# A change to a kernel

A Trainium2 kernel in raw Bass. Each change is traced through the code before it is run; then its result is given, and at the end why.

## The inputs

From the reference program:

~~~python
kernel_name = 'mk_macaron_d1_jaxref_r8_d4f7f5'
_drawn_inputs = setup_inputs
def setup_inputs(seed: int=0):
    np.random.seed(seed)
    _w = jnp.asarray
    def _L0_attn_setup():
        import jax, jax.numpy as jnp
        import numpy as np
        import math
        N_HEADS = 16
        def _rope_cache(seq_len, head_dim, dtype):
            half = head_dim // 2
            inv_freq = 1.0 / 10000.0 ** (jnp.arange(half, dtype=jnp.float32) / half)
            t = jnp.arange(seq_len, dtype=jnp.float32)
            freqs = jnp.einsum('t,f->tf', t, inv_freq)
            cos = jnp.repeat(jnp.cos(freqs), 2, axis=-1).astype(dtype)
            sin = jnp.repeat(jnp.sin(freqs), 2, axis=-1).astype(dtype)
            return (cos, sin)
        def _rotate_half(x):
            x1 = x[..., ::2]
            x2 = x[..., 1::2]
            return jnp.stack((-x2, x1), axis=-1).reshape(x.shape)
        key = jax.random.key(seed)
        ks = jax.random.split(key, 5)
        B, T, D = (2, 256, 256)
        s = 1.0 / math.sqrt(D)
        return {'x': jax.random.normal(ks[0], (B, T, D), dtype=jnp.float32), 'Wq': jax.random.normal(ks[1], (D, D), dtype=jnp.float32) * s, 'Wk': jax.random.normal(ks[2], (D, D), dtype=jnp.float32) * s, 'Wv': jax.random.normal(ks[3], (D, D), dtype=jnp.float32) * s, 'Wo': jax.random.normal(ks[4], (D, D), dtype=jnp.float32) * s}
    _L0_attn_in = _L0_attn_setup()
    def _L0_ffn_setup():
        import jax, jax.numpy as jnp
        import numpy as np
        HIDDEN = 256
        INTER = 704
        B, S = (2, 256)
        def _ternary(key, shape):
            return jax.random.randint(key, shape, -1, 2).astype(jnp.float32)
        key = jax.random.key(seed)
        ks = jax.random.split(key, 7)
        x = jax.random.normal(ks[0], (B, S, HIDDEN), dtype=jnp.float32)
        gate_w = _ternary(ks[1], (INTER, HIDDEN))
        up_w = _ternary(ks[2], (INTER, HIDDEN))
        down_w = _ternary(ks[3], (HIDDEN, INTER))
        gate_s = jax.random.uniform(ks[4], (INTER,), minval=0.01, maxval=0.1, dtype=jnp.float32)
        up_s = jax.random.uniform(ks[5], (INTER,), minval=0.01, maxval=0.1, dtype=jnp.float32)
        down_s = jax.random.uniform(ks[6], (HIDDEN,), minval=0.01, maxval=0.1, dtype=jnp.float32)
        return {'x': x, 'gate_w': gate_w, 'up_w': up_w, 'down_w': down_w, 'gate_s': gate_s, 'up_s': up_s, 'down_s': down_s}
    _L0_ffn_in = _L0_ffn_setup()
    _d = {'L0_attn_x': _L0_attn_in['x'], 'L0_attn_Wq': _L0_attn_in['Wq'], 'L0_attn_Wk': _L0_attn_in['Wk'], 'L0_attn_Wv': _L0_attn_in['Wv'], 'L0_attn_Wo': _L0_attn_in['Wo'], 'L0_ffn_gate_w': _L0_ffn_in['gate_w'], 'L0_ffn_up_w': _L0_ffn_in['up_w'], 'L0_ffn_down_w': _L0_ffn_in['down_w'], 'L0_ffn_gate_s': _L0_ffn_in['gate_s'], 'L0_ffn_up_s': _L0_ffn_in['up_s'], 'L0_ffn_down_s': _L0_ffn_in['down_s']}
    _x0 = _d['L0_attn_x']
    _d['L0_attn_x'] = jax.random.normal(jax.random.fold_in(jax.random.key(seed), 1), (4, 1024, 256), dtype=_x0.dtype)
    del _x0
    return _d
def setup_inputs(seed=0):
    import zlib
    import numpy as np
    out = dict(_drawn_inputs(seed))
    spreads = {}
    factors = {}
    for name, (base, spread) in spreads.items():
        noise = np.random.default_rng([zlib.crc32(name.encode()), seed]).standard_normal(out[name].shape)
        drawn = base * np.exp(spread * noise) if base else spread * noise
        out[name] = jnp.asarray(drawn.astype(out[name].dtype))
    for name, factor in factors.items():
        out[name] = (out[name] * factor).astype(out[name].dtype)
    return out
~~~

## The kernel

This version passes the check below. Parts that the changes do not touch are left out, as marked.

~~~python
from contextlib import ExitStack
import numpy as np
import concourse.bass as bass
from concourse import mybir
from concourse.alu_op_type import AluOpType as ALU
F32 = mybir.dt.float32
F32R = mybir.dt.float32r
BF16 = mybir.dt.bfloat16
ACT = mybir.ActivationFunctionType
AX = mybir.AxisListType.X
P = 128
B, T, D = 4, 1024, 256
H, HD = 16, 16
INTER = 704
NT = B * T // P
BT = T // P
NI = 6
GUW = 2 * INTER
NG = 4
LAG = 1
# ... lines 21 to 31 left out
    def wait(self, *toks):
        for tok in toks:
            if tok is None:
                continue
            sem, val = tok
            if self.seen.get(sem, 0) < val:
                self.seen[sem] = val
                self.ops.append((None, sem, val))
    def do(self, fn, sem=None, by=1, general=False):
        self.ops.append((fn, sem, by) if not general else (fn, sem, by, True))
        if sem is not None:
            sem.n += by
            return (sem, sem.n)
        return None
    def mark(self):
        return len(self.ops)
# ... lines 48 to 58 left out
class Ring:
    def __init__(self, bufs):
        self.bufs = bufs
        self.free = [[] for _ in bufs]
        self.at = -1
    def take(self):
        self.at = (self.at + 1) % len(self.bufs)
        return self.at, self.bufs[self.at], self.free[self.at]
def macaron(nc, x_in, wgu, wd, wqkv, wo, gsc, usc, dsc, ident_in, cos_in, sin_in, strip_in, out):
    ctx = ExitStack()
    with ctx:
        mem_base = 16512
        cursor = [mem_base]
        def place(name, shape, dt=F32, at=None):
            size = int(np.prod(shape[1:])) * (2 if dt == BF16 else 4)
            off = cursor[0] if at is None else at
            t = nc.alloc_sbuf_tensor_at(name, list(shape), dt, offset=off)
            if at is None:
                cursor[0] = (off + size + 31) // 32 * 32
                assert cursor[0] <= 229344, (name, cursor[0])
            return t
        sems = {}
        def sem(name):
            if name not in sems:
                sems[name] = Sem(ctx.enter_context(nc.semaphore(name)))
            return sems[name]
        PE, DVE, ACTE, POOL, SP = Queue(), Queue(), Queue(), Queue(), Queue()
        tn, ve, sc, gp = nc.tensor, nc.vector, nc.scalar, nc.gpsimd
        psum = ctx.enter_context(nc.psum_tensor("psum", [P, 8, 512], F32))
        X = place("X", [P, NT, D])
        IDT = place("IDT", [P, P])
# ... lines 90 to 92 left out
        DS = place("DS", [P, D])
        GS = place("GS", [P, NI])
        US = place("US", [P, NI])
# ... lines 96 to 98 left out
        FS = place("FS", [1, 1])
        FLAG = place("FLAG", [1, 2], mybir.dt.int32)
        WQH = place("WQH", [P, 2, 768], F32R)
# ... lines 102 to 108 stand in the diff
            toks = [(s, s.n) for s in sems.values() if s.n]
            for q in (PE, DVE, ACTE, POOL, SP):
                q.wait(*toks)
        def load(name, dst, src):
            return SP.do(lambda: nc.sync.dma_start(dst, src), sem(name), 16)
# ... lines 114 to 117 left out
        def banks(*ids):
            r = Ring([psum[:, i, :] for i in ids])
            r.free = [psfree[i] for i in ids]
            return r
        def release(free, *toks):
            free[:] = [t for t in toks if t is not None]
        def layernorm_stats(tiles, ST, MV, VE, RS, free, tag):
            n = len(tiles)
            DVE.wait(*free)
            for i, t in enumerate(tiles):
                DVE.wait(xtok[t])
                a = DVE.do(lambda i=i, t=t: ve.bn_stats(ST[:, i, :], X[:, t, :]), sem("dve_bn" + tag))
            DVE.wait(a)
            for i in range(n):
                a = DVE.do(lambda i=i: ve.bn_aggr(MV[:, i, :], ST[:, i, :]), sem("dve_bn" + tag))
            DVE.wait(a)
            v = DVE.do(lambda: ve.tensor_scalar(VE[:, 0:n], MV[:, 0:n, 1], EPS, None, ALU.add), sem("dve_var" + tag))
            POOL.wait(v, nh_tok)
            return POOL.do(lambda: gp.tensor_tensor(RS[:, 0:n], VE[:, 0:n], NH[:, 0:n], ALU.pow), sem("pool_rstd" + tag))
        def normalise(i, t, XN, MV, RS, rstd, tag):
            DVE.wait(rstd)
            return DVE.do(lambda: ve.tensor_scalar(XN[:, i, :], X[:, t, :], MV[:, i, 0:1], RS[:, i:i + 1],
# ... lines 140 to 151 stand in the diff
            d = DVE.do(lambda: ve.tensor_scalar(FL[:, 2:4], FL[:, 0:2], 0.0, None, ALU.not_equal), sem("dve_flag"))
            PE.wait(d, nh_tok)
            bank, free = psum[:, 6, :], psfree[6]
            PE.wait(*free)
            t = PE.do(lambda: tn.matmul(bank[0:1, 0:2], ONE[:, 0:1], FL[:, 2:4], start=True, stop=True), sem("pe_flag"))
            DVE.wait(t)
            d = DVE.do(lambda: ve.tensor_reduce(out=FS[0:1, 0:1], in_=bank[0:1, 0:2], axis=AX, op=ALU.add), sem("dve_flag"))
            release(free, d)
            DVE.wait(d)
# ... lines 161 to 228 stand in the diff
            hl_tok, hh_tok = {}, {}
            st_free = []
            xn_tok = {}
            rstd = {}
            def ln_stats(c):
# ... lines 234 to 246 stand in the diff
                        PE.wait(xn_tok[c, i])
                        tok = PE.do(lambda kt=kt, i=i, bank=bank: tn.transpose(
# ... lines 249 to 267 stand in the diff
                return tok
            def gate_up(c, i):
                _, gb, gfree = gu.take()
                gt = up_matmuls(c, 2 * P * i, gb, gfree)
                if i < 5:
                    _, ub, ufree = gu.take()
                    ut = up_matmuls(c, 2 * P * i + P, ub, ufree)
                    gp_, up_ = slice(0, P), slice(0, P)
                else:
                    ub, ut = gb, gt
# ... lines 278 to 297 stand in the diff
                if i == 5:
                    gu_tok[c] = ut
            def down(c, pr):
                _, bank, free = dn.take()
                PE.wait(*free)
                for tt in range(2):
# ... lines 304 to 311 stand in the diff
                                start=(n == 0), stop=(n == 17)), sem("pe_dn" + tag) if last else None,
                                general=w is WDL)
# ... lines 314 to 320 stand in the diff
                release(free, d)
                t = 4 * c + 2 * pr
                POOL.wait(d, xn_tok[c, 3])
                a = POOL.do(lambda: gp.tensor_tensor(X[:, t:t + 2, :], X[:, t:t + 2, :], t2[:, :, :], ALU.add),
                            sem("pool_x" + tag))
                release(tfree, a)
                xtok[t] = xtok[t + 1] = a
# ... lines 328 to 410 stand in the diff
            np_free, nm_free = {0: [], 1: []}, {0: [], 1: []}
            nm_dma = {}
            def qkv_steps(b, pr):
                t0 = BT * b + 2 * pr
                tiles = [t0, t0 + 1]
                s = {}
                def stats():
                    s["rstd"] = layernorm_stats(tiles, ST, MV, VE, RS, st_free, "_a")
# ... lines 419 to 428 stand in the diff
                    PE.wait(*free)
                    tok = product(bank, i, 0, 512, k, hi, lo, WQH, WQL, wq_tok)
                    t = 2 * pr + i
                    DVE.wait(tok, tab, *t1_free)
# ... lines 433 to 439 stand in the diff
                    for g in range(NG):
                        POOL.wait(*r_read.get(NG * b + g - 6, []))
                    POOL.wait(d)
# ... lines 443 to 449 stand in the diff
                                dst[:, :, :, e0], v1[:, :, :, e0], v2[:, :, :, e1], ALU.add), sem("pool_r"))
                    release(t1_free, r)
                    r_tok[b, pr] = r
                def val():
                    k, hi, lo, lfree = s["lh"]
                    _, bank, free = misc.take()
                    PE.wait(*free)
# ... lines 457 to 463 stand in the diff
                    release(free, v_tok[b])
                return [stats, norm, turn, lambda: qk(0), lambda: qk(1), val]
            def lhs_parts(src, ready, done):
                _, bank, free = misc.take()
                k, _, lfree = lh.take()
                PE.wait(ready, *free)
# ... lines 470 to 477 left out
                ACTE.wait(tok, *lfree)
                hi = ACTE.do(lambda: sc.activation(LH[k][:, :, :, :], b4, ACT.Copy), sem("act_lh"))
# ... lines 480 to 484 left out
            def product(dst, i, col, n, k, hi, lo, wh, wl, wtok):
                m = 0
                PE.wait(*wtok)
                for kt in range(2):
                    for x, w, need in ((LH, wh, hi), (LL, wh, lo), (LH, wl, hi)):
                        PE.wait(need)
# ... lines 491 to 495 left out
            def stack_steps(gr, half):
                b, g = divmod(gr, NG)
                s = {}
                GH, GL, g_read = GH2[half], GL2[half], g_free[half]
                def turn():
                    _, bank, free = misc.take()
                    PE.wait(r_tok[b, 2 * half], r_tok[b, 2 * half + 1], *free)
                    for i in range(4):
                        src = R[gr % 6][:, 4 * half + i, :, :].rearrange("p a n -> p (a n)")
                        tok = PE.do(lambda i=i, src=src: tn.transpose(bank[:, i * P:(i + 1) * P], src, IDT[:, :]),
                                    sem("pe_zT") if i == 3 else None)
                    r_read.setdefault(gr, []).append(tok)
                    ACTE.wait(tok, *g_read)
                    hi = ACTE.do(lambda: sc.activation(GH[:, :], bank, ACT.Copy), sem("act_gh"))
                    DVE.wait(hi, *g_read)
                    lo = DVE.do(lambda: ve.tensor_tensor(GL[:, :], bank, f32(GH[:, :]), ALU.subtract), sem("dve_gl"))
                    release(free, lo)
                    s["parts"] = hi, lo
                def move():
# ... lines 515 to 517 left out
                    for slot, (qs, ks) in enumerate(((GH, GH), (GH, GL), (GL, GH))):
                        for p in range(2):
                            o = 32 * slot
                            todo.append((q[o:o + 32, p, n], qs[32 * p:32 * p + 32, :]))
                            for hh in range(2):
                                i, o = 64 + 32 * p + 16 * hh, 32 * slot + 16 * hh
                                todo.append((k[o:o + 16, p, hh, n], ks[i:i + 16, :]))
# ... lines 525 to 531 stand in the diff
                    release(g_read, *toks)
                    qk_tok[gr, half] = toks
                return [turn, move]
            g_free = [[], []]
            def max_steps(gr):
                q, k = Q[gr % 2], K[gr % 2]
                np_, nm = NP[gr % 2], NM[gr % 2]
                def score(t, ch, h):
                    c2 = t // 4
                    p, hh = divmod(h, 2)
                    n = 512 if ch < c2 else (t % 4 + 1) * P
                    nn = max(n, 256)
                    _, bank, free = sm.take()
                    PE.wait(*qk_tok[gr, ch], *qk_tok[gr, c2], *free)
# ... lines 546 to 553 left out
                    else:
                        DVE.wait(tab)
# ... lines 556 to 605 left out
            def units(gr):
                return [(gr, c2, j) for c2 in range(2) for j in range(4 * c2 + 4)]
            def expo_steps(u):
# ... lines 609 to 616 left out
                def head(h):
                    p, hh = divmod(h, 2)
                    _, bank, free = st.take()
                    PE.wait(nm_dma[gr, c2], *qk_tok[gr, c2], *qk_tok[gr, j // 4], *free)
                    tok = PE.do(lambda: tn.matmul(
                        bank[:, base:512], kk[0:100, p, hh, j * P:(j + 1) * P],
                        q[0:100, p, 512 * c2 + base:512 * c2 + 512], start=True, stop=True), sem("pe_st"))
                    ACTE.wait(tok, *pt_free[k])
# ... lines 625 to 627 left out
                    if h == 3:
# ... lines 629 to 632 left out
                        if d >= 0:
                            POOL.wait(e)
# ... lines 635 to 640 left out
            def weigh(done):
                (gr, c2, j), k, skip, n, e = done
                b, g = divmod(gr, NG)
                if j == 0:
                    _, bank, free = ob.take()
# ... lines 646 to 652 stand in the diff
                    v = V[b % 2][:, j, col:col + 32]
                    tok = PE.do(lambda h=h, v=v: tn.matmul(
# ... lines 655 to 658 left out
                if last:
                    ACTE.wait(tok, *os_free)
                    o_tok[gr, c2] = ACTE.do(lambda: sc.activation(OS[:, :], bank, ACT.Copy), sem("act_o"))
                    release(free, o_tok[gr, c2])
            os_free, rc_free = [], []
            o_tok = {}
            def divide(gr, c2):
                b, g = divmod(gr, NG)
                _, bank, free = misc.take()
                PE.wait(o_tok[gr, c2], *free)
# ... lines 669 to 674 left out
                r = DVE.do(lambda: ve.reciprocal(RC[:, :], v[:, :, 16]), sem("dve_rc"))
                DVE.wait(r, *on_free[b % 2])
# ... lines 677 to 688 left out
                def turn():
                    dst = []
                    s["lh"] = lhs_parts(lambda i, kt: ON[b % 2][:, t + i, kt * P:(kt + 1) * P], on_tok[b], dst)
                    release(on_free[b % 2], *dst)
# ... lines 693 to 709 left out
            def spread(steps, a, z):
                return [(a + (z - a) * (i + 0.5) / len(steps), f) for i, f in enumerate(steps)]
            def spread_by(steps, a, z):
                whole, at, plan = sum(n for n, _ in steps), 0, []
                for n, f in steps:
                    plan.append((a + (z - a) * (at + n / 2) / whole, f))
                    at += n
                return plan
            late = {}
            def timetable(gr):
                b, g = divmod(gr, NG)
                plan = [(0.55, lambda: divide(gr, 0))]
# ... lines 722 to 729 left out
                if gr + 2 < 4 * NG:
                    turn, move = stack_steps(gr + 2, 0)
                    turn1, move1 = stack_steps(gr + 2, 1)
                    plan += [(0.62, turn), (0.73, move), (0.93, turn1)]
# ... lines 734 to 790 stand in the diff
        def _(eng):
            SP.play(eng)
        @block.gpsimd
        def _(eng):
            POOL.play(eng)
        @block.scalar
        def _(eng):
            ACTE.play(eng)
        @block.vector
        def _(eng):
            DVE.play(eng)
        @block.tensor
        def _(eng):
# ... lines 804 to 813 left out
def rope_tables():
    half = HD // 2
# ... lines 816 to 827 left out
    gt, ut = a["ffn_gate_w"].T, a["ffn_up_w"].T
# ... lines 829 to 833 left out
    wd = np.zeros((NI * P, D), np.float32)
# ... lines 835 to 837 left out
    us = np.zeros((P, NI), np.float32)
# ... lines 839 to 867 left out
~~~

## The check

Each version is built for the chip and then run in the instruction-level simulator with its race detector on. The run must end, and the outputs must be finite and agree with the reference within bounds. A version can fail by a data race, a semaphore race, a deadlock, NaN or inf, wrong values, a read of memory that it has not written, or a refusal by the build. The simulator fills memory that was never written with NaN and refuses most reads of bytes that still belong to an earlier tile. The race detector takes semaphore waits and drains, with what follows from them, as order. Queue order serves between TensorE's matmuls and transposes, except in the row-tile case below; on another engine it does not order a compute instruction's write after an earlier compute instruction's read, whatever the distance. It also counts as data races, when nothing orders them, two engines on one PSUM bank and 32-partition quadrant, reads included; two matmuls from different row tiles of one tiling mode into one bank and quadrant; and two Pool instructions in which different Q7 cores both read or both write the same 16 partitions, the cores being counted from each operand's start partition. A wait on an engine's compute instruction covers its earlier compute instructions. Most reads of SBUF or PSUM bytes last written under another tensor's name are refused, padding included.

## Change 1, to the kernel above

~~~diff
--- before.py
+++ after.py
@@ -102,7 +102,48 @@
         WQL = place("WQL", [P, 2, 768], F32R)
         WOH = place("WOH", [P, 2, D], F32R)
         WOL = place("WOL", [P, 2, D], F32R)
-        region = cursor[0]
+        raw1 = cursor[0]
+        R = [place(f"R{i}", [P, BT, 2, 64]) for i in range(4)]
+        V = [place("V0", [P, BT, 288])]
+        XNA = place("XNa", [P, 2, D])
+        LH = [place("LH", [P, 2, 2, P], F32R)]
+        LL = [place("LL", [P, 2, 2, P], F32R)]
+        rot = cursor[0]
+        T1 = place("T1", [P, 32, HD])
+        T2A = place("T2a", [P, 32, HD])
+        rest1 = cursor[0]
+        R += [place(f"R{i}", [P, BT, 2, 64]) for i in range(4, 6)]
+        qk0 = cursor[0]
+        Q = [place("Q0", [P, 2, T], F32R)]
+        K = [place("K0", [P, 2, 2, T], F32R)]
+        q1 = cursor[0]
+        Q += [place("Q1", [P, 2, T], F32R)]
+        vk1 = cursor[0]
+        V += [place("V1", [P, BT, 288])]
+        K += [place("K1", [P, 2, 2, T], F32R)]
+        gsplit = cursor[0]
+        GH2 = [place(f"GH{i}", [P, 512], F32R) for i in range(2)]
+        GL2 = [place(f"GL{i}", [P, 512], F32R) for i in range(2)]
+        pt0 = cursor[0]
+        ONR = place("ONR", [2, 2 * T], F32R, at=pt0)
+        PT = [place(f"PT{i}", [P, 4, 512]) for i in range(3)]
+        on0 = cursor[0]
+        ON = [place(f"ON{i}", [P, BT, D]) for i in range(2)]
+        os0 = cursor[0]
+        OS = place("OS", [P, 512])
+        NMT = Ring([place("NMT", [8, 512], F32R)])
+        NP_AT = cursor[0]
+        NP = [place(f"NP{i}", [P, 2, 8, 4]) for i in range(2)]
+        NM = [place(f"NM{i}", [P, 2, 4, 4, 2], F32R) for i in range(2)]
+        RC = place("RC", [P, 16])
+        ST = place("STa", [P, 2, 6])
+        MV = place("MVa", [P, 2, 2])
+        VE = place("VEa", [P, 2])
+        RS = place("RSa", [P, 2])
+        STF = place("STf", [P, 4, 6])
+        MVF = place("MVf", [P, 4, 2])
+        VEF = place("VEf", [P, 4])
+        RSF = place("RSf", [P, 4])
         def f32(ap):
             return ap.bitcast(F32)
         def barrier():
@@ -140,12 +181,12 @@
                                                    ALU.subtract, ALU.mult), sem("dve_xn" + tag))
         POOL.do(lambda: gp.memset(ONE[:, :], 1.0), sem("pool_const"))
         nh_tok = POOL.do(lambda: gp.memset(NH[:, :], -0.5), sem("pool_const"))
-        marks, flag_tok = [], []
+        marks, flag_tok, raw_read, over = [], [], [], {}
         def weights_flag(WGL, WDL, wgl_tok, wdl_tok):
-            DVE.wait(wgl_tok)
+            DVE.wait(*wgl_tok)
             DVE.do(lambda: ve.tensor_reduce(out=FL[:, 0:1], in_=f32(WGL[:, :, :]), axis=mybir.AxisListType.XY, op=ALU.max,
                                             apply_absolute_value=True), sem("dve_flag"))
-            DVE.wait(wdl_tok)
+            DVE.wait(*wdl_tok)
             d = DVE.do(lambda: ve.tensor_reduce(out=FL[:, 1:2], in_=f32(WDL[:, :, :]), axis=mybir.AxisListType.XY,
                                                 op=ALU.max, apply_absolute_value=True), sem("dve_flag"))
             DVE.wait(d)
@@ -161,68 +202,101 @@
             d = DVE.do(lambda: ve.tensor_copy(FLAG[0:1, 0:1], FS[0:1, 0:1]), sem("dve_flag"))
             flag_tok.append(d)
         def ffn(ph):
-            cursor[0] = region
             tag = f"_f{ph}"
-            WGH = place("WGH" + tag, [P, 2, GUW], F32R)
-            WGL = place("WGL" + tag, [P, 2, GUW], F32R)
-            WDH = place("WDH" + tag, [P, NI, D], F32R)
-            WDL = place("WDL" + tag, [P, NI, D], F32R)
-            XN = place("XNf" + tag, [P, 4, D])
-            XH = [place(f"XHf{i}" + tag, [P, 2, 512], F32R) for i in range(2)]
-            XL = [place(f"XLf{i}" + tag, [P, 2, 512], F32R) for i in range(2)]
-            G = Ring([place(f"G{i}" + tag, [P, 512]) for i in range(2)])
-            HF = Ring([place(f"HF{i}" + tag, [P, 512]) for i in range(2)])
-            HH = [place(f"HH{i}" + tag, [P, NI, 512], F32R) for i in range(2)]
-            HL = [place(f"HL{i}" + tag, [P, NI, 512], F32R) for i in range(2)]
-            T2 = Ring([place(f"T2{i}" + tag, [P, 2, D]) for i in range(2)])
-            ST = place("STf" + tag, [P, 4, 6])
-            MV = place("MVf" + tag, [P, 4, 2])
-            VE = place("VEf" + tag, [P, 4])
-            RS = place("RSf" + tag, [P, 4])
-            RG = place("RG" + tag, [P, 2, GUW])
-            RD = place("RD" + tag, [P, NI, D])
-            if ph == 1:
-                RQ = place("RQ" + tag, [P, 2, 768])
-                RO = place("RO" + tag, [P, 2, D])
-            xt = banks(0, 1)
-            gu = banks(2, 3, 4, 5)
-            dn = banks(6, 7)
-            if ph == 1:
+            here = [None]
+            def lay(name, shape, dt=F32, at=None):
+                if at is not None:
+                    here[0] = at
+                size = int(np.prod(shape[1:])) * 4
+                t = place(name + tag, shape, dt, at=here[0])
+                here[0] += size
+                return t
+            first = ph == 1
+            RG = lay("RG", [P, 2, GUW], at=raw1)
+            if first:
+                RD = lay("RD", [P, NI, D])
+                RQ = lay("RQ", [P, 2, 768])
+                RO = lay("RO", [P, 2, D])
+                assert here[0] <= rot
+                WGH = lay("WGH", [P, 2, GUW], F32R, at=rest1)
+                WGL = lay("WGL", [P, 2, GUW], F32R)
+                WDH = lay("WDH", [P, NI, D], F32R)
+            else:
+                WGH = lay("WGH", [P, 2, GUW], F32R)
+                RD = lay("RD", [P, NI, D], at=rest1)
+                WGL = lay("WGL", [P, 2, GUW], F32R, at=qk0)
+                WDH = lay("WDH", [P, NI, D], F32R)
+            WDL = lay("WDL", [P, NI, D], F32R)
+            XN = lay("XN", [P, 4, D], at=None if first else rot)
+            XH, XL, HH, HL = [], [], [], []
+            for i in range(2):
+                XH.append(lay(f"XH{i}", [P, 2, 512], F32R, at=None if first else (on0, gsplit)[i]))
+                XL.append(lay(f"XL{i}", [P, 2, 512], F32R))
+            G = [lay(f"G{i}", [P, 512], at=None if first or i else q1) for i in range(2)]
+            HF = [lay(f"HF{i}", [P, 512]) for i in range(2)]
+            for i in range(2):
+                HH.append(lay(f"HH{i}", [P, NI, 512], F32R, at=None if first else (pt0, vk1)[i]))
+                HL.append(lay(f"HL{i}", [P, NI, 512], F32R))
+            T2 = [lay(f"T2{i}", [P, 2, D], at=None if first or i else os0) for i in range(2)]
+            if first:
+                assert here[0] <= NP_AT
+            G, HF, T2 = Ring(G), Ring(HF), Ring(T2)
+            ST, MV, VE, RS = STF, MVF, VEF, RSF
+            xt = banks(5, 6)
+            gu = banks(1, 2, 3, 4)
+            dn = banks(0, 7)
+            need = (lambda name: []) if first else (lambda name: over[name]())
+            wg_cols = [(0, 384), (384, 768), (768, 1152), (1152, GUW)]
+            wd_rows = [(0, 3), (3, NI)]
+            tk = {"id": None, "sc": None, "ds": None}
+            rg_tok, rd_tok, wgh_tok, wgl_tok, wdh_tok, wdl_tok = {}, {}, {}, {}, {}, {}
+            def load_gate_up():
+                src = wgu.rearrange("(k p) n -> p k n", p=P)
+                SP.wait(*need("RG"))
+                for i, (a, z) in enumerate(wg_cols):
+                    rg_tok[i] = load(f"dma_rg{i}" + tag, RG[:, :, a:z], src[:, :, a:z])
+            def load_down():
+                src = wd.rearrange("(k p) n -> p k n", p=P)
+                SP.wait(*need("RD"))
+                for i, (a, z) in enumerate(wd_rows):
+                    rd_tok[i] = load(f"dma_rd{i}" + tag, RD[:, a:z, :], src[:, a:z, :])
+            def loads():
                 def load_x(c):
                     tok = load(f"dma_x{c}", X[:, 4 * c:4 * c + 4, :], xsrc[:, 4 * c:4 * c + 4, :])
                     for t in range(4 * c, 4 * c + 4):
                         xtok[t] = tok
                 load_x(0)
-                id_tok = load("dma_id", IDT[:, :], ident_in)
-            else:
-                id_tok = None
-            rg_tok = load("dma_rg", RG[:, :, :], wgu.rearrange("(k p) n -> p k n", p=P))
-            if ph == 1:
+                tk["id"] = ACTE.do(lambda: nc.scalar.dma_start(IDT[:, :], ident_in), sem("dma_id"), 16)
+                load_gate_up()
                 load("dma_sc", GS[:, :], gsc)
-                sc_tok = load("dma_sc", US[:, :], usc)
+                tk["sc"] = load("dma_sc", US[:, :], usc)
                 load_x(1)
-            else:
-                sc_tok = None
-            rd_tok = load("dma_rd", RD[:, :, :], wd.rearrange("(k p) n -> p k n", p=P))
-            if ph == 1:
-                ds_tok = load("dma_ds", DS[:, :], dsc.unsqueeze(0).broadcast_to([P, D]))
+                load_down()
+                tk["ds"] = load("dma_ds", DS[:, :], dsc.unsqueeze(0).broadcast_to([P, D]))
                 for c in range(2, 8):
                     load_x(c)
-                rq_tok = load("dma_rq", RQ[:, :, :], wqkv.rearrange("(k p) n -> p k n", p=P))
-                ro_tok = load("dma_ro", RO[:, :, :], wo.rearrange("(k p) n -> p k n", p=P))
+                tk["rq"] = load("dma_rq", RQ[:, :, :], wqkv.rearrange("(k p) n -> p k n", p=P))
+                tk["ro"] = load("dma_ro", RO[:, :, :], wo.rearrange("(k p) n -> p k n", p=P))
                 load("dma_tab", COS[:, :, :], cos_in)
                 load("dma_tab", SIN[:, :, :], sin_in)
                 load("dma_tab", STRIP[:, :], strip_in)
-            else:
-                ds_tok = None
             def split(dst_h, dst_l, raw, tok, name):
-                DVE.wait(tok)
+                DVE.wait(tok, *need("QK0"))
                 h = DVE.do(lambda: ve.tensor_copy(dst_h, raw), sem("dve_wh" + name))
-                POOL.wait(h)
+                POOL.wait(h, *need("QK0"))
                 return h, POOL.do(lambda: gp.tensor_tensor(dst_l, raw, f32(dst_h), ALU.subtract), sem("pool_wl" + name))
-            for i in range(2):
-                DVE.do(lambda i=i: ve.memset(f32(HH[i][0:64, 5, :]), 0.0), sem("dve_hz" + tag))
-                hz = DVE.do(lambda i=i: ve.memset(f32(HL[i][0:64, 5, :]), 0.0), sem("dve_hz" + tag))
+            def split_gate_up(i):
+                c = slice(*wg_cols[i])
+                wgh_tok[i], wgl_tok[i] = split(WGH[:, :, c], WGL[:, :, c], RG[:, :, c], rg_tok[i], tag)
+            def split_down(i):
+                c = slice(*wd_rows[i])
+                wdh_tok[i], wdl_tok[i] = split(WDH[:, c, :], WDL[:, c, :], RD[:, c, :], rd_tok[i], tag)
+            hz = {}
+            def clear():
+                for i in range(2):
+                    DVE.wait(*need(f"HH{i}"))
+                    DVE.do(lambda i=i: ve.memset(f32(HH[i][0:64, 5, :]), 0.0), sem("dve_hz" + tag))
+                    hz[i] = DVE.do(lambda i=i: ve.memset(f32(HL[i][0:64, 5, :]), 0.0), sem("dve_hz" + tag))
             pe_xT = {}
             xh_tok, xl_tok = {}, {}
             gu_tok, dn_tok = {}, {}
@@ -234,13 +308,13 @@
                 rstd[c] = layernorm_stats(range(4 * c, 4 * c + 4), ST, MV, VE, RS, st_free, tag)
             def ln_norm(c, i):
                 if i == 0:
-                    DVE.wait(pe_xT.get((c - 1, 1)))
+                    DVE.wait(pe_xT.get((c - 1, 1)), *need("XN"))
                 xn_tok[c, i] = normalise(i, 4 * c + i, XN, MV, RS, rstd[c], tag)
                 if i == 3:
                     release(st_free, xn_tok[c, i])
-            def transposes(c):
-                PE.wait(id_tok)
-                for kt in range(2):
+            def transposes(c, kts=(0, 1)):
+                PE.wait(tk["id"])
+                for kt in kts:
                     _, bank, free = xt.take()
                     PE.wait(*free)
                     for i in range(4):
@@ -249,19 +323,20 @@
                             bank[:, i * P:(i + 1) * P], XN[:, i, kt * P:(kt + 1) * P], IDT[:, :]),
                             sem("pe_xT" + tag) if i == 3 else None)
                     pe_xT[c, kt] = tok
-                    ACTE.wait(tok, gu_tok.get(c - 2))
+                    ACTE.wait(tok, gu_tok.get(c - 2), *need(f"XH{c % 2}"))
                     xh_tok[c, kt] = ACTE.do(lambda kt=kt, bank=bank: sc.activation(
                         XH[c % 2][:, kt, :], bank, ACT.Copy), sem("act_xh" + tag))
-                    DVE.wait(xh_tok[c, kt], gu_tok.get(c - 2))
+                    DVE.wait(xh_tok[c, kt], gu_tok.get(c - 2), *need(f"XH{c % 2}"))
                     xl_tok[c, kt] = DVE.do(lambda kt=kt, bank=bank: ve.tensor_tensor(
                         XL[c % 2][:, kt, :], bank, f32(XH[c % 2][:, kt, :]), ALU.subtract), sem("dve_xl" + tag))
                     release(free, xl_tok[c, kt])
             def up_matmuls(c, col, bank, free):
-                PE.wait(wgh_tok, wgl_tok, *free)
+                part = next(i for i, (a, z) in enumerate(wg_cols) if a <= col < z)
+                PE.wait(wgh_tok[part], wgl_tok[part], *free)
                 parts = [(WGH, XH, 0, xh_tok), (WGL, XH, 0, xh_tok), (WGH, XL, 0, xl_tok),
                          (WGH, XH, 1, xh_tok), (WGL, XH, 1, xh_tok), (WGH, XL, 1, xl_tok)]
-                for n, (w, x, kt, need) in enumerate(parts):
-                    PE.wait(need[c, kt])
+                for n, (w, x, kt, ready) in enumerate(parts):
+                    PE.wait(ready[c, kt])
                     tok = PE.do(lambda kt=kt, w=w, x=x, n=n: tn.matmul(
                         bank, w[:, kt, col:col + P], x[c % 2][:, kt, :], start=(n == 0), stop=(n == 5)),
                         sem("pe_gu" + tag) if n == 5 else None, general=w is WGL)
@@ -278,20 +353,20 @@
                     gp_, up_ = slice(0, 64), slice(64, P)
                 _, g, gf = G.take()
                 _, hf, hfree = HF.take()
-                ACTE.wait(gt, sc_tok, *gf)
+                ACTE.wait(gt, tk["sc"], *gf, *need("G"))
                 a = ACTE.do(lambda: sc.activation(g[up_, :], gb[gp_, :], ACT.Silu, scale=GS[gp_, i:i + 1]),
                             sem("act_silu" + tag))
                 if i < 5:
                     release(gfree, a)
-                DVE.wait(a, ut, sc_tok, *hfree)
+                DVE.wait(a, ut, tk["sc"], *hfree, *need("G"))
                 h = DVE.do(lambda: ve.scalar_tensor_tensor(hf[up_, :], ub[up_, :], US[up_, i:i + 1], g[up_, :],
                                                            ALU.mult, ALU.mult), sem("dve_h" + tag))
                 release(ufree if i < 5 else gfree, h)
                 release(gf, h)
-                DVE.wait(h, hz, dn_tok.get((c - 2, 1)))
+                DVE.wait(h, hz[c % 2], dn_tok.get((c - 2, 1)), *need(f"HH{c % 2}"))
                 hh_tok[c, i] = DVE.do(lambda: ve.tensor_copy(HH[c % 2][up_, i, :], hf[up_, :]), sem("dve_hh" + tag))
                 q, en, name = (POOL, gp, "pool_hl") if i < 5 else (DVE, ve, "dve_hl")
-                q.wait(hh_tok[c, i], dn_tok.get((c - 2, 1)))
+                q.wait(hh_tok[c, i], hz[c % 2], dn_tok.get((c - 2, 1)), *need(f"HH{c % 2}"))
                 hl_tok[c, i] = q.do(lambda: en.tensor_tensor(
                     HL[c % 2][up_, i, :], hf[up_, :], f32(HH[c % 2][up_, i, :]), ALU.subtract), sem(name + tag))
                 release(hfree, hl_tok[c, i])
@@ -304,8 +379,8 @@
                     n = 0
                     s = slice((2 * pr + tt) * P, (2 * pr + tt + 1) * P)
                     for i in range(NI):
-                        for h, w, need in ((HH, WDH, hh_tok), (HH, WDL, hh_tok), (HL, WDH, hl_tok)):
-                            PE.wait(need[c, i], wdl_tok, wdh_tok)
+                        for h, w, ready in ((HH, WDH, hh_tok), (HH, WDL, hh_tok), (HL, WDH, hl_tok)):
+                            PE.wait(ready[c, i], wdl_tok[i // 3], wdh_tok[i // 3])
                             last = n == 17 and tt == 1
                             tok = PE.do(lambda tt=tt, i=i, h=h, w=w, n=n, s=s: tn.matmul(
                                 bank[:, tt * D:(tt + 1) * D], h[c % 2][:, i, s], w[:, i, :],
@@ -314,7 +389,7 @@
                             n += 1
                 dn_tok[c, pr] = tok
                 _, t2, tfree = T2.take()
-                DVE.wait(tok, ds_tok, *tfree)
+                DVE.wait(tok, tk["ds"], *tfree, *need("T2"))
                 d = DVE.do(lambda: ve.scalar_tensor_tensor(
                     t2[:, :, :], bank.rearrange("p (a b) -> p a b", a=2), 0.5,
                     DS[:, :].unsqueeze(1).broadcast_to([P, 2, D]), ALU.mult, ALU.mult), sem("dve_t2" + tag))
@@ -328,83 +403,71 @@
                 if ph == 2:
                     SP.wait(a)
                     SP.do(lambda: nc.sync.dma_start(xdst[:, t:t + 2, :], X[:, t:t + 2, :]), sem("dma_out"), 16)
-            ln_stats(0)
-            for i in range(4):
-                ln_norm(0, i)
-            transposes(0)
-            wgh_tok, wgl_tok = split(WGH[:, :, :], WGL[:, :, :], RG[:, :, :], rg_tok, tag)
-            wdh_tok, wdl_tok = split(WDH[:, :, :], WDL[:, :, :], RD[:, :, :], rd_tok, tag)
-            if ph == 1:
-                weights_flag(WGL, WDL, wgl_tok, wdl_tok)
-            else:
+            def start():
+                return [lambda: ln_stats(0), lambda: ln_norm(0, 0), lambda: ln_norm(0, 1), lambda: ln_norm(0, 2),
+                        lambda: ln_norm(0, 3), lambda: transposes(0, (0,)), lambda: transposes(0, (1,))]
+            def prepare():
+                return ([lambda i=i: split_gate_up(i) for i in range(4)] + [lambda i=i: split_down(i) for i in range(2)])
+            def main(side, begin):
+                side = list(side)
+                clear()
+                if not first:
+                    marks.append(PE.mark())
+                for c in range(8):
+                    if first and c == 1:
+                        weights_flag(WGL, WDL, list(wgl_tok.values()), list(wdl_tok.values()))
+                        PE.wait(flag_tok[0])
+                        marks.append(PE.mark())
+                    for i in range(NI):
+                        gate_up(c, i)
+                        if c >= begin and side:
+                            side.pop(0)()
+                        if c < 7 and i == 0:
+                            ln_stats(c + 1)
+                        if i in (1, 2):
+                            if c < 7:
+                                ln_norm(c + 1, 2 * i - 2)
+                                ln_norm(c + 1, 2 * i - 1)
+                            if c:
+                                down(c - 1, i - 1)
+                        if c < 7 and i in (2, 3):
+                            transposes(c + 1, (i - 2,))
+                    if first and c == 1:
+                        wq = split(WQH[:, :, :], WQL[:, :, :], RQ[:, :, :], tk["rq"], "_q")
+                        wo_ = split(WOH[:, :, :], WOL[:, :, :], RO[:, :, :], tk["ro"], "_o")
+                        raw_read.extend([*wgl_tok.values(), *wdl_tok.values(), wq[1], wo_[1]])
+                assert not side
+                down(7, 0)
+                down(7, 1)
                 marks.append(PE.mark())
-            for c in range(8):
-                if ph == 1 and c == 1:
-                    PE.wait(flag_tok[0])
-                    marks.append(PE.mark())
-                gate_up(c, 0)
-                gate_up(c, 1)
-                if c:
-                    down(c - 1, 0)
-                    down(c - 1, 1)
-                if c < 7:
-                    ln_stats(c + 1)
-                for i in range(2, 6):
-                    gate_up(c, i)
-                    if c < 7:
-                        ln_norm(c + 1, i - 2)
-                if c < 7:
-                    transposes(c + 1)
-                if ph == 1 and c == 1:
-                    split(WQH[:, :, :], WQL[:, :, :], RQ[:, :, :], rq_tok, "_q")
-                    split(WOH[:, :, :], WOL[:, :, :], RO[:, :, :], ro_tok, "_o")
-            down(7, 0)
-            down(7, 1)
-            marks.append(PE.mark())
+            return loads, load_gate_up, load_down, prepare, start, main
         def attention():
-            cursor[0] = region
-            R = [place(f"R{i}", [P, BT, 2, 64]) for i in range(6)]
-            V = [place(f"V{i}", [P, BT, 288]) for i in range(2)]
-            Q = [place(f"Q{i}", [P, 2, T], F32R) for i in range(2)]
-            K = [place(f"K{i}", [P, 2, 2, T], F32R) for i in range(2)]
-            GH2 = [place(f"GH{i}", [P, 512], F32R) for i in range(2)]
-            GL2 = [place(f"GL{i}", [P, 512], F32R) for i in range(2)]
-            PT = [place(f"PT{i}", [P, 4, 512]) for i in range(3)]
-            ONR = place("ONR", [2, 2 * T], F32R, at=cursor[0] - 8192)
-            ON = [place(f"ON{i}", [P, BT, D]) for i in range(2)]
-            XN = place("XNa", [P, 2, D])
-            LH = [place("LH", [P, 2, 2, P], F32R)]
-            LL = [place("LL", [P, 2, 2, P], F32R)]
-            T1 = place("T1", [P, 32, HD])
-            T2 = place("T2a", [P, 32, HD])
-            OS = place("OS", [P, 512])
-            NP = [place(f"NP{i}", [P, 2, 8, 4]) for i in range(2)]
-            NM = [place(f"NM{i}", [P, 2, 4, 4, 2], F32R) for i in range(2)]
-            NMT = Ring([place("NMT", [8, 512], F32R)])
-            RC = place("RC", [P, 16])
-            ST = place("STa", [P, 2, 6])
-            MV = place("MVa", [P, 2, 2])
-            VE = place("VEa", [P, 2])
-            RS = place("RSa", [P, 2])
             st = banks(0, 1)
             sm = banks(2, 3, 4)
             misc = banks(5, 6)
             ob = banks(7)
             lh = Ring([0])
-            for i in range(2):
-                vone = POOL.do(lambda i=i: gp.memset(V[i][:, :, :], 1.0), sem("pool_ones"))
-            POOL.do(lambda: gp.memset(f32(ONR[:, :]), 1.0), sem("pool_ones"))
-            for i in range(2):
-                kz = POOL.do(lambda i=i: gp.memset(f32(K[i][:, :, :, :]), 0.0), sem("pool_ones"))
-            SP.wait(kz)
-            for i in range(2):
+            vone, one = {}, {}
+            def values_ones(i):
+                POOL.wait(*raw_read)
+                vone[i] = POOL.do(lambda: gp.memset(V[i][:, :, :], 1.0), sem("pool_ones"))
+            def keys_ones(i, zero):
+                SP.wait(zero)
                 for hh in range(2):
                     o = 96 + 2 * hh
-                    one = SP.do(lambda i=i, hh=hh, o=o: nc.sync.dma_start(
-                        f32(K[i][o:o + 2, :, hh, :]), f32(ONR[:, :]).rearrange("r (p n) -> r p n", p=2)), sem("dma_one"), 16)
-            tab = (sem("dma_tab"), sem("dma_tab").n)
+                    one[i] = SP.do(lambda i=i, hh=hh, o=o: nc.sync.dma_start(
+                        f32(K[i][o:o + 2, :, hh, :]), f32(ONR[:, :]).rearrange("r (p n) -> r p n", p=2)),
+                        sem(f"dma_one{i}"), 16)
+            def constants():
+                ones = POOL.do(lambda: gp.memset(f32(ONR[:, :]), 1.0), sem("pool_ones"))
+                zero = DVE.do(lambda: ve.memset(f32(K[0][:, :, :, :]), 0.0), sem("dve_kz"))
+                SP.wait(ones)
+                keys_ones(0, zero)
+                keys_ones(1, POOL.do(lambda: gp.memset(f32(K[1][:, :, :, :]), 0.0), sem("pool_ones")))
+                values_ones(1)
+            tab = (sem("dma_tab"), 48)
             r_tok, v_tok = {}, {}
-            r_read, v_read = {}, {}
+            r_read, v_read = {g: raw_read for g in range(-6, 0)}, {-2: raw_read}
             xn_free, st_free, t1_free = [], [], []
             qk_tok, qk_free = {}, {(i, j): [] for i in range(2) for j in range(2)}
             on_tok, on_free = {}, {0: [], 1: []}
@@ -419,10 +482,10 @@
                 def norm():
                     DVE.wait(*xn_free)
                     for i, t in enumerate(tiles):
-                        s["xn"] = normalise(i, t, XN, MV, RS, s["rstd"], "_a")
+                        s["xn"] = normalise(i, t, XNA, MV, RS, s["rstd"], "_a")
                     release(st_free, s["xn"])
                 def turn():
-                    s["lh"] = lhs_parts(lambda i, kt: XN[:, i, kt * P:(kt + 1) * P], s["xn"], xn_free)
+                    s["lh"] = lhs_parts(lambda i, kt: XNA[:, i, kt * P:(kt + 1) * P], s["xn"], xn_free)
                 def qk(i):
                     k, hi, lo, lfree = s["lh"]
                     _, bank, free = misc.take()
@@ -433,7 +496,7 @@
                     ps = bank.rearrange("p (h d) -> p h d", d=HD)
                     DVE.do(lambda: ve.tensor_tensor(T1[:, :, :], ps, COS[:, t, :].unsqueeze(1).broadcast_to([P, 32, HD]),
                                                     ALU.mult), sem("dve_rope"))
-                    d = DVE.do(lambda: ve.tensor_tensor(T2[:, :, :], ps,
+                    d = DVE.do(lambda: ve.tensor_tensor(T2A[:, :, :], ps,
                                                         SIN[:, t, :].unsqueeze(1).broadcast_to([P, 32, HD]),
                                                         ALU.mult), sem("dve_rope"))
                     release(free, d)
@@ -443,7 +506,7 @@
                     for g in range(NG):
                         dst = R[(NG * b + g) % 6][:, t, :, :].rearrange("p a (h d) -> p a h d", d=HD)
                         v1 = T1[:, :, :].rearrange("p (a h) d -> p a h d", a=2)[:, :, 4 * g:4 * g + 4, :]
-                        v2 = T2[:, :, :].rearrange("p (a h) d -> p a h d", a=2)[:, :, 4 * g:4 * g + 4, :]
+                        v2 = T2A[:, :, :].rearrange("p (a h) d -> p a h d", a=2)[:, :, 4 * g:4 * g + 4, :]
                         for e in range(2):
                             e0, e1 = slice(8 * e, 8 * e + 8), slice(8 - 8 * e, 16 - 8 * e)
                             r = POOL.do(lambda dst=dst, v1=v1, v2=v2, e0=e0, e1=e1: gp.tensor_tensor(
@@ -457,7 +520,7 @@
                     for i in range(2):
                         tok = product(bank[:, i * D:(i + 1) * D], i, 512, 256, k, hi, lo, WQH, WQL, wq_tok)
                     release(lfree, tok)
-                    ACTE.wait(tok, vone, *v_read.get(b - 2, []))
+                    ACTE.wait(tok, vone[b % 2], *v_read.get(b - 2, []))
                     v_tok[b] = ACTE.do(lambda: sc.activation(
                         V[b % 2][:, 2 * pr:2 * pr + 2, 0:272].rearrange("p a (h n) -> p a h n", n=17)[:, :, :, 0:16],
                         bank.rearrange("p (a h n) -> p a h n", a=2, n=16), ACT.Copy), sem("act_v"))
@@ -525,7 +588,7 @@
                     toks = []
                     for queue, eng, part, ds in ((SP, nc.sync, todo[:CUT], sem(f"dma_qk{half}")),
                                                  (POOL, nc.gpsimd, todo[CUT:], sem(f"dma_qkp{half}"))):
-                        queue.wait(*s["parts"], one, *qk_free[gr % 2, half])
+                        queue.wait(*s["parts"], one[gr % 2], *qk_free[gr % 2, half])
                         for dst, src in part:
                             tok = queue.do(lambda eng=eng, dst=dst, src=src: eng.dma_start(f32(dst), f32(src)), ds, 16)
                         toks.append(tok)
@@ -646,7 +709,7 @@
                     PE.wait(*free)
                     obank[0] = (bank, free)
                 bank, free = obank[0]
-                PE.wait(e, v_tok[b], vone)
+                PE.wait(e, v_tok[b], vone[b % 2])
                 last = j == 4 * c2 + 3
                 for h in range(4):
                     col = 17 * (4 * g + h)
@@ -734,57 +797,83 @@
                     late[gr + 1] += [(0.06, move1)]
                 side = []
                 if b + 1 < B:
-                    for pr in {0: (0,), 1: (1, 2), 2: (3,), 3: ()}[g]:
+                    for pr in ((0,), (1, 2), (3,), ())[g]:
                         side += qkv_steps(b + 1, pr)
                 if b:
-                    for pr in {0: (0,), 1: (), 2: (1,), 3: (2, 3)}[g]:
+                    for pr in ((0,), (), (1,), (2, 3))[g] if b + 1 < B else ((0,), (1,), (2, 3), ())[g]:
                         side += oproj_steps(b - 1, pr)
                 plan += spread(side, 0.15, 0.95)
+                if gr == 4 * NG - 2:
+                    plan += [(0.97, load_gate_up2), (0.98, load_down2)]
+                if gr == 4 * NG - 1:
+                    plan += spread(prepare2(), 0.1, 0.6) + spread(start2(), 0.6, 0.95)
                 return sorted(plan, key=lambda x: x[0])
-            for pr in range(4):
-                for f in qkv_steps(0, pr):
+            over.update(
+                RG=lambda: [t for g in range(12, 16) for t in r_read[g]] + v_read[2],
+                RD=lambda: r_read[10] + r_read[11],
+                QK0=lambda: qk_free[0, 0] + qk_free[0, 1],
+                XN=lambda: t1_free,
+                XH0=lambda: on_free[0],
+                XH1=lambda: g_free[0] + g_free[1],
+                G=lambda: qk_free[1, 0] + qk_free[1, 1],
+                HH0=lambda: pt_free[0] + pt_free[1] + pt_free[2],
+                HH1=lambda: v_read[3] + qk_free[1, 0] + qk_free[1, 1],
+                T2=lambda: os_free + NMT.free[0])
+            def early():
+                return [lambda: values_ones(0)] + qkv_steps(0, 0) + qkv_steps(0, 1)
+            def run():
+                constants()
+                for f in stack_steps(0, 0) + qkv_steps(0, 2) + qkv_steps(0, 3):
                     f()
-            for half in range(2):
-                for f in stack_steps(0, half):
-                    f()
-            for tiles, shift, rows in max_steps(0):
+                (tiles, shift, rows), (tiles1, shift1, rows1) = max_steps(0)
                 for _, f in tiles:
                     f()
                 shift()
+                for f in stack_steps(0, 1):
+                    f()
                 rows()
-            for f in stack_steps(1, 0):
-                f()
-            turn, move = stack_steps(1, 1)
-            turn()
-            late[0] = [(0.06, move)]
+                for f in stack_steps(1, 0):
+                    f()
+                turn, move = stack_steps(1, 1)
+                turn()
+                late[0] = spread_by(tiles1, 0.0, 0.25) + [(0.255, shift1), (0.27, rows1), (0.06, move)]
+                groups()
+            def tail():
+                out = [lambda: divide(4 * NG - 1, 1)]
+                for pr in range(4):
+                    out += oproj_steps(B - 1, pr)
+                return out
             pend = []
-            for gr in range(4 * NG):
-                plan = timetable(gr)
-                us = units(gr)
-                room = [512 - max(j - 4 * c2, 0) * P for _, c2, j in us]
-                room = [n + 150 for n in room]
-                at = 0
-                for n, u in enumerate(us):
-                    for h, step in enumerate(expo_steps(u)):
-                        step()
-                        now = (sum(room[:n]) + room[n] * (h + 1) / 4) / sum(room)
-                        while at < len(plan) and plan[at][0] < now:
-                            plan[at][1]()
-                            at += 1
-                        if h == 0 and len(pend) > LAG:
-                            weigh(pend.pop(0))
-                assert at == len(plan)
-            while pend:
-                weigh(pend.pop(0))
-            divide(4 * NG - 1, 1)
-            for pr in range(4):
-                for f in oproj_steps(B - 1, pr):
-                    f()
-        ffn(1)
+            def groups():
+                for gr in range(4 * NG):
+                    plan = timetable(gr)
+                    us = units(gr)
+                    room = [512 - max(j - 4 * c2, 0) * P for _, c2, j in us]
+                    room = [n + 150 for n in room]
+                    at = 0
+                    for n, u in enumerate(us):
+                        for h, step in enumerate(expo_steps(u)):
+                            step()
+                            now = (sum(room[:n]) + room[n] * (h + 1) / 4) / sum(room)
+                            while at < len(plan) and plan[at][0] < now:
+                                plan[at][1]()
+                                at += 1
+                            if h == 0 and len(pend) > LAG:
+                                weigh(pend.pop(0))
+                    assert at == len(plan)
+                while pend:
+                    weigh(pend.pop(0))
+            return early, run, tail
+        loads1, _, _, prepare1, start1, main1 = ffn(1)
+        loads2, load_gate_up2, load_down2, prepare2, start2, main2 = ffn(2)
+        early, run, tail = attention()
+        loads1()
+        for f in start1() + prepare1():
+            f()
+        main1(early(), 3)
         barrier()
-        attention()
-        barrier()
-        ffn(2)
+        run()
+        main2(tail(), 0)
         SP.wait((sem("dma_out"), sem("dma_out").n))
         block = ctx.enter_context(nc.Block())
         @block.sync
~~~

### Trace

1. Hunks in order.
- Layout: attention buffers are placed once from `raw1`; `ONR` moves to `at=pt0`; `STF`..`RSF` are added.
- `weights_flag`: token lists.
- `ffn`: `lay` at fixed offsets, split loads (`dma_rg0..3`, `dma_rd0..1`), banks 5,6 / 1-4 / 0,7, `need`/`over`.
- LN, transposes, gate_up, down: waits from `need`, per-part weight tokens, dict `hz`.
- `main`: interleaves `side`.
- `attention`: the ones set-up becomes `values_ones`, `keys_ones`, `constants`; `dma_one` is split into `dma_one0`/`dma_one1`; `XNA`, `T2A`, `vone[b % 2]`, `one[gr % 2]`.
- Driver: early qkv inside main1, run, main2 with the tail; only one barrier remains.

2. Offsets from `raw1`, in bytes: R0-3 0-16384, V0 to 25600, XNA/LH/LL to 31744 (`rot`), T1/T2A to 35840 (`rest1`), R4-5 to 44032 (`qk0`), Q0/K0 to 68608 (`q1`), Q1 to 76800 (`vk1`), V1/K1 to 102400 (`gsplit`), GH/GL to 110592 (`pt0`), PT to 135168 (`on0`), ON to 151552 (`os0`), OS/NMT to 155648 (`NP_AT`).
Phase 1: RG 11264, RD 6144, RQ 6144, RO 2048 end at 25600, below `rot`. From `rest1`, WGH through T2 end at 152576, below `NP_AT`. Both asserts hold. The absolute total depends on omitted lines.

3. Phase 2: RG+WGH end at 22528, inside R0-3/V0; RD ends at 41984; WGL/WDH/WDL end at 67584; XN fills T1/T2A; XH0/XL0 fill ON0; XH1/XL1 fill GH/GL; G/HF fill Q1; HH0/HL0 fill PT; HH1/HL1 end at 101376; T2 fills OS/NMT. Each has an `over` entry naming the buffers beneath it, and WGH is ordered through `rg_tok`, which followed `need("RG")`.

4. Are the `over` lists complete when evaluated? `load_gate_up2` runs at 0.97 of group 14. The reads of R by groups 12-15 come from `stack_steps(gr + 2)`, whose last turn is at 0.93 of group 13. `prepare2` starts at 0.1 of group 15, after group 14's units were issued. XH0 needs ON0 (b=2), whose oproj is spread over groups 12-14. T2 is first used in down(0,0) at c=1, after `tail`'s divide was popped at c=0, i=0. These close on the printed order, although the omitted appends to `qk_free` and `pt_free` are unseen.

5. Does early qkv read WQH/WQL before they are written? At c=1 DVE copies WQH and POOL writes WQL. At c>=3 `layernorm_stats` issues POOL's `pow` later in that queue; `normalise` does `DVE.wait(rstd)`, and PE does `PE.wait(ready, ...)` on that xn token. A wait on rstd covers POOL's earlier WQL write, and xn covers DVE's WQH write. Ordered whatever `wq_tok` holds.

6. Early R and V0 writes over RG/RD/RQ/RO: `r_read` for -6..-1 and `v_read[-2]` refer to `raw_read`, filled at c=1; `POOL.wait(*r_read.get(NG * b + g - 6, []))` and `POOL.wait(*raw_read)` carry it. Each POOL subtraction waited for DVE's copy, so both raw readers are covered. Thirteen side steps fit thirty slots.

7. FFN loop, c=0: i=0 issues `ln_stats(1)`; i=1 norms 0,1; i=2 norms 2,3 then transposes(1,(0,)); i=3 kt 1. At c=1, down(0,0) follows i=1 and down(0,1) follows i=2. c=7 skips norms and ends with down(7,*). HH reuse at c=2 waits for `dn_tok` (0,1), issued at c=1. The rings over banks 5 and 6 share `psfree` lists, and each visible take and release sits in one call.

8. Late score tiles: in group 0, room is 1880 for c2=0 and 4528 for c2=1, so c2=1 starts at 0.293. `rows1` at 0.27 runs after unit 3's h=1 (now about 0.272), before `nm_dma[0,1]` is needed.

9. Now `constants`. `ones` writes ONR. `keys_ones(0, zero)` issues two DMAs reading ONR, ending in `one[0]`; `keys_ones(1, ...)` issues two more reading the same ONR, ending in `one[1]` on another semaphore. ONR is 2\*1024\*4 = 8192 bytes at `pt0`, exactly PT0 on partitions 0-1. Which wait holds the first PT0 write until the K1 DMAs have read ONR?

10. Old code: one `dma_one` semaphore, and every move waited for its last token, so any `qk_tok` implied all four reads were done. New: `queue.wait(*s["parts"], one[gr % 2], ...)`. For group 0, `stack_steps(0,0)` and `(0,1)` wait for `one[0]` only. The first wait on `one[1]` is in `stack_steps(1,0)`'s move, on SP and POOL.

11. Follow the ACT write in group 0, unit 0. PE waits for `nm_dma[0,0]`, `qk_tok[0,0]` and bank releases; ACT waits for that matmul and `pt_free[k]`. `nm_dma[0,0]` comes from `rows()`, called before `stack_steps(1,0)`. Earlier ACT work, the turn of `(1,1)`, waits for `r_tok[0,2]`, `r_tok[0,3]` and `g_free[1]`, the tokens of move (0,1). None descends from a wait on `one[1]`. Omitted lines cannot use `one` as a token, since it is now a dict.

12. Could SP order supply it? SP issued the ones DMAs before the group-0 moves, but the Trainium skill's DMA page says completion is not FIFO per issuing engine and names the completion semaphore as the ordering. It does say that a later descriptor's completion on one SDMA engine's queue means an earlier one has finished reading, so silicon may be safe here. The detector is stated to take semaphore waits and drains; on those terms the read of ONR and the write of PT0 are unordered.

13. Does the slot matter? The numbering of `k` is omitted. PT0 is one of three buffers, so its first write should fall in the first three units. The move at 0.06 waits for `one[1]` only on SP and POOL, and its tokens go to `qk_tok[1,1]`, which group 0's units do not use.

14. Deadlock: each visible token is created before it is waited on, so queue construction order is a topological order. `tab` at 48 equals three loads of 16.

15. Weighing: phase-2 reuse and the early qkv look ordered. The K1 ones DMAs, which read ONR while ACT may write PT0 over it, lack a covering wait. The forecast is a data race between those, with doubt over how the detector treats DMAs of one queue.

Verdict before the run: it fails with a data race (chance of passing: 36 in 100).

### Result

The version passed the check.

## Why change 1 passed

A near version failed with a semaphore race:

~~~text
SemaphoreRace: SP (I-245) waits for semaphore $159 dma_one >= 32, which can be met by SP (I-237) (incremented it to 16), SP (I-238) (incremented it to 32) and also by SP (I-240) (incremented it to 48), SP (I-241) (incremented it to 64): on hardware the wait may pass after either.
~~~

From that version to this one:

~~~diff
--- before.py
+++ after.py
@@ -458,5 +458,5 @@
                     one[i] = SP.do(lambda i=i, hh=hh, o=o: nc.sync.dma_start(
                         f32(K[i][o:o + 2, :, hh, :]), f32(ONR[:, :]).rearrange("r (p n) -> r p n", p=2)),
-                        sem("dma_one"), 16)
+                        sem(f"dma_one{i}"), 16)
             def constants():
                 ones = POOL.do(lambda: gp.memset(f32(ONR[:, :]), 1.0), sem("pool_ones"))
~~~

The easiest place to break is the ones rows of K. The change lets moves start on `one[gr % 2]`, while `keys_ones(0, zero)` and `keys_ones(1, ...)` each issue two DMAs, and between the pairs SP waits only for the clearing of K1 (`SP.wait(zero)`), not for K0's DMAs. The line that keeps this right is `sem(f"dma_one{i}"), 16)`. Each semaphore then receives only its own two increments of 16, so a wait for 32 needs both in full.

The near version differs only in `sem("dma_one")`. There `one[0]` is the value 32 on a semaphore that K1's DMAs raise further. The message names SP (I-245) waiting for `dma_one >= 32`, met by I-237 and I-238 or also by I-240 and I-241, which reach 48 and 64. I-245 is likely the first move's wait; the message gives no source line. K1's increments could fill the count before K0's rows land.

The deciding rule is in the message. The Trainium skill's DMA page states the same: DMAs in flight sharing one semaphore can satisfy a wait early, so each in-flight slot needs its own.

The starting kernel also used one `dma_one`, but its single `one` was the last token, 64, the total of all four DMAs, so no later increment could stand in.

On a chip. No chip run of this version is shown, and a pass in the simulator leaves that open.

The trace in hindsight. The forecast was wrong. Steps 9 to 11 are right that no wait on `one[1]` comes before the PT0 write. Step 12 went astray, and step 15 rests on it. Step 12 cited the relevant rule, that a later completion on one engine's queue means an earlier descriptor has finished reading, then assumed the checker gives it no credit; it left out that the check also takes as order what follows from semaphore waits.

The printed code carries that rule further. The ONR copies have an outer dimension of 2, so by the DMA page they use the two lowest-numbered engines. The later SP move starts with `q[o:o + 32, p, n]`, 32 partitions and so all 16 engines. Its completion, through `qk_tok`, gates PE and then ACT's PT write. By that page K1's reads of ONR are finished by then. The run reports no race there; that the detector credits this chain is likely, not shown.

Step 9 noticed "another semaphore" and step 10 recalled the single one, but neither asked what `>= 32` would mean on a shared semaphore, the risk the split removes. The offsets in steps 2 and 3 and the fractions in step 8 recount correctly.

To carry over. When a change replaces one wait for a DMA group's total by separate waits for parts of it, check that each part has its own semaphore, or that every increment a wait does not count is ordered after that wait or after the increments it counts. Before calling a DMA's source overwritten early, check whether a later waited DMA on the same queue covers the same engines, since the DMA page then grants that the reads are finished.
